# A change to a kernel

A Trainium2 kernel in raw Bass. Each change is traced through the code before it is run; then its result is given, and at the end why.

## The inputs

From the reference program:

~~~python
kernel_name = 'mk_gnn_preln_d1_gnn_r8_e1dc40'
_drawn_inputs = setup_inputs
def setup_inputs(seed: int=0):
    np.random.seed(seed)
    _w = jnp.asarray
    def _rec_inputs():
        import jax
        import jax.numpy as jnp
        _gk = jax.random.key(seed)
        x = -0.000202 + 1 * jax.random.normal(jax.random.fold_in(_gk, 1), (12500, 128), jnp.float32)
        src = jax.random.randint(jax.random.fold_in(_gk, 2), (200000,), 0, 12500, jnp.int32)
        dst = jax.random.randint(jax.random.fold_in(_gk, 3), (200000,), 0, 12500, jnp.int32)
        _o = jnp.argsort(dst, stable=True)
        src = src[_o]
        dst = dst[_o]
        edge_attr_128 = -8.16379e-05 + 0.999858 * jax.random.normal(jax.random.fold_in(_gk, 12), (200000, 128), jnp.float32)
        edge_weight = jax.random.uniform(jax.random.fold_in(_gk, 13), (200000,), jnp.float32, 0.0, 0.999998)
        return (x, src, dst, edge_attr_128, edge_weight)
    x, src, dst, edge_attr_128, edge_weight = _rec_inputs()
    def _L0_gnn_setup():
        import jax, jax.numpy as jnp
        import numpy as np
        N_NODES = 6250
        N_EDGES = 100000
        D = 128
        EPS = 1e-12
        key = jax.random.key(seed)
        ks = jax.random.split(key, 12)
        s = 1.0 / np.sqrt(D)
        return {'node_features': jax.random.normal(ks[0], (N_NODES, D), jnp.float32), 'edge_features': jax.random.normal(ks[1], (N_EDGES, D), jnp.float32), 'src': jax.random.randint(ks[2], (N_EDGES,), 0, N_NODES, jnp.int32), 'dst': jax.random.randint(ks[3], (N_EDGES,), 0, N_NODES, jnp.int32), 'edge_weight_raw': jax.random.uniform(ks[4], (N_EDGES,), jnp.float32), 'W_pool': jax.random.normal(ks[5], (D, D), jnp.float32) * s, 'b_pool': jnp.zeros((D,), jnp.float32), 'W1_self': jax.random.normal(ks[6], (D, D), jnp.float32) * s, 'W1_neigh': jax.random.normal(ks[7], (D, D), jnp.float32) * s, 'b1': jnp.zeros((D,), jnp.float32), 'W2_self': jax.random.normal(ks[8], (D, D), jnp.float32) * s, 'W2_neigh': jax.random.normal(ks[9], (D, D), jnp.float32) * s, 'b2': jnp.zeros((D,), jnp.float32)}
    _L0_gnn_all = _L0_gnn_setup()
    _L0_gnn_in = {k: v for k, v in _L0_gnn_all.items() if k in ('W_pool', 'b_pool', 'W1_self', 'W1_neigh', 'b1', 'W2_self', 'W2_neigh', 'b2')}
    del _L0_gnn_all
    return {'x': x, 'src': src, 'dst': dst, 'edge_attr_128': edge_attr_128, 'edge_weight': edge_weight, 'L0_gnn_W_pool': _L0_gnn_in['W_pool'], 'L0_gnn_b_pool': _L0_gnn_in['b_pool'], 'L0_gnn_W1_self': _L0_gnn_in['W1_self'], 'L0_gnn_W1_neigh': _L0_gnn_in['W1_neigh'], 'L0_gnn_b1': _L0_gnn_in['b1'], 'L0_gnn_W2_self': _L0_gnn_in['W2_self'], 'L0_gnn_W2_neigh': _L0_gnn_in['W2_neigh'], 'L0_gnn_b2': _L0_gnn_in['b2']}
def setup_inputs(seed=0):
    import zlib
    import numpy as np
    out = dict(_drawn_inputs(seed))
    spreads = {'L0_gnn_b_pool': (0.0, 0.8), 'L0_gnn_b1': (0.0, 0.8), 'L0_gnn_b2': (0.0, 0.1)}
    factors = {'edge_weight': 8.0, 'L0_gnn_W_pool': 8.0, 'L0_gnn_W1_neigh': 8.0, 'L0_gnn_W2_neigh': 8.0}
    for name, (base, spread) in spreads.items():
        noise = np.random.default_rng([zlib.crc32(name.encode()), seed]).standard_normal(out[name].shape)
        drawn = base * np.exp(spread * noise) if base else spread * noise
        out[name] = jnp.asarray(drawn.astype(out[name].dtype))
    for name, factor in factors.items():
        out[name] = (out[name] * factor).astype(out[name].dtype)
    return out
~~~

## The kernel

This version passes the check below. Parts that the changes do not touch are left out, as marked.

~~~python
from contextlib import ExitStack
import concourse.bass as bass
from concourse import mybir
P = 128
D = 128
N = 12500
E = 200000
NT = 98
NP = NT * P
TS = 1563
EP = TS * P
T = 16
NB = (TS + T - 1) // T
# ... lines 14 to 19 stand in the diff
K = 88
LOADS = [1, 1, 2, 4, 5, 6, 6]
# ... lines 22 to 31 stand in the diff
ACT = mybir.ActivationFunctionType
F32 = mybir.dt.float32
BF16 = mybir.dt.bfloat16
I32 = mybir.dt.int32
def tiles_of(g):
    if g >= NGR:
        return range(NGR * GT + (g - NGR) * GT, NGR * GT + (g - NGR + 1) * GT)
    return range(g * GT, min(g * GT + GT, NT))
def steps_of(b):
    return range(b * T, min(b * T + T, TS))
def hist_of(b):
    return [k for k in (2 * (b - H0), 2 * (b - H0) + 1) if 0 <= k < NB]
def build(nc, x, src, dstx, ew, w_pool, b_pool, w1s, w1n, b1, w2s, w2n, b2, out):
    feat = nc.dram_tensor("feat_tab", (NP, D), F32).ap()
    htab = nc.dram_tensor("h_tab", (NP, D), F32).ap()
    scan1 = nc.dram_tensor("scan1", (EP, RW), F32).ap()
    scan2 = nc.dram_tensor("scan2", (EP, D), F32).ap()
    with ExitStack() as ctx:
        def sb(name, shape, dt=F32):
            return ctx.enter_context(nc.sbuf_tensor(name, shape, dt))
        def ps(name, shape, dt=F32):
            return ctx.enter_context(nc.psum_tensor(name, shape, dt))
        def sem(name):
            return ctx.enter_context(nc.semaphore(name))
        A = sb("A", [P, NT, D])
        G = sb("G", [P, NG, D])
        S = sb("S", [P, NS, T, RW])
        TMP = S[:, NS - 1, :, :].rearrange("p t d -> p (t d)")[:, 0:TS]
        SRC = sb("SRC", [P, TS], I32)
        nh, nl = T * NT, T * P
        CP = sb("CP", [P, nh + nl])
        CUR = CP[:, 0:TS].bitcast(I32)
        PRV = CP[:, nh:nh + TS].bitcast(I32)
        HI = CP[:, 0:nh].bitcast(BF16).rearrange("p (k t n) -> p k t n", k=2, t=T)
        LO = CP[:, nh:nh + nl].bitcast(BF16).rearrange("p (k t n) -> p k t n", k=2, t=T)
        EW = sb("EW", [P, TS])
        M = sb("M", [P, TS])
        C = sb("C", [P, TS])
        WS = sb("WS", [P, TS])
        HB = sb("HB", [P, TS], BF16)
        LB = sb("LB", [P, TS], BF16)
        U = sb("U", [P, K * D])
        XR = U[:, :].rearrange("p (k d) -> p k d", d=D)
        at = [0]
        def part(*shape):
            n = 1
            for k in shape:
                n *= k
            at[0] += n
            assert at[0] <= K * D
            v = U[:, at[0] - n:at[0]]
            return v.rearrange("p (a b c) -> p a b c", b=shape[1], c=shape[2])
        NR = part(NRS, GT, RW)
        NTT = part(2, GT, P)
        RST = part(3, GT, D)
        X = part(3, GT, D)
        BB = sb("BB", [P, D])
        F = sb("F", [P, 3, GT, D])
        FR = sb("FR", [P, RW])
        CX = sb("CX", [P, P + 1])
        W = sb("W", [P, 5, D])
        BR = sb("BR", [1, 2, D])
        ident = sb("ident", [P, P])
# ... lines 95 to 101 stand in the diff
        cnt = sb("cnt", [P, 1])
        q = sb("q", [P, 1], I32)
        ac = sb("ac", [P, 1])
        eqf = sb("eqf", [P, 1])
        dg = sb("dg", [P, 2, P])
        abc = sb("abc", [P, P])
        cbc = sb("cbc", [P, P])
        cwx = sb("cwx", [P, P + 1])
# ... lines 110 to 115 stand in the diff
        rstd = sb("rstd", [P, NGX * GT])
        nmr = sb("nmr", [P, NGX * GT])
        deg = sb("deg", [P, NT])
        tot = sb("tot", [P, NT])
        inc = sb("inc", [P, NT])
        ef = sb("ef", [P, NT])
        eidx = sb("eidx", [P, NT], I32)
        has = sb("has", [P, NT])
        rdeg = sb("rdeg", [P, NT])
        sc1 = sb("sc1", [P, NT])
        sc2 = sb("sc2", [P, NT])
        ss = sb("ss", [P, NT])
        nr = sb("nr", [P, NT])
        rn = sb("rn", [P, NT])
        pT = [ps(f"pT{i}", [P, GT, P]) for i in range(2)]
        pM = [ps(f"pM{i}", [P, GT, D]) for i in range(2)]
        pH = ps("pH", [P, 512])
        pR = [ps(f"pR{i}", [P, 512]) for i in range(2)]
        pC = ps("pC", [P, 512])
        s_w = sem("s_w")
        s_b = sem("s_b")
        s_bb = sem("s_bb")
        s_srcx = sem("s_srcx")
        s_src = sem("s_src")
        s_dst = sem("s_dst")
        s_ew = sem("s_ew")
        s_cst = sem("s_cst")
        s_x = [sem(f"s_x{i}") for i in range(len(LOADS))]
        s_add = sem("s_add")
        s_var = sem("s_var")
        s_sq = sem("s_sq")
        s_st = sem("s_st")
        s_norm = sem("s_norm")
        s_tp = sem("s_tp")
        s_h0 = sem("s_h0")
        s_pm = sem("s_pm")
        s_feat = sem("s_feat")
        s_fst = [sem(f"s_fst{i}") for i in range(3)]
        s_v = sem("s_v")
        s_dg = sem("s_dg")
# ... lines 156 to 164 stand in the diff
        s_hc = sem("s_hc")
        s_cum = sem("s_cum")
        s_e = sem("s_e")
        s_rp = sem("s_rp")
        s_rc = sem("s_rc")
        s_lt = sem("s_lt")
        s_cx = sem("s_cx")
        s_cp = sem("s_cp")
        s_fg = sem("s_fg")
        s_ff = sem("s_ff")
        s_fs = sem("s_fs")
        s_n = [sem(f"s_n{i}") for i in range(NRS * GT)]
        s_sc = sem("s_sc")
        s_mt = sem("s_mt")
        s_nt = sem("s_nt")
        s_mm = sem("s_mm")
        s_rst = sem("s_rst")
        s_ssq = sem("s_ssq")
        s_nsq = sem("s_nsq")
        s_rn = sem("s_rn")
        s_hn = sem("s_hn")
        s_hst = [sem(f"s_hst{i}") for i in range(3)]
        s_qt = sem("s_qt")
        s_qh = sem("s_qh")
        s_qp = sem("s_qp")
        s_qc = sem("s_qc")
        s_x2 = [sem(f"s_xx{i}") for i in range(3)]
        s_y = sem("s_y")
        s_ost = [sem(f"s_ost{i}") for i in range(3)]
        def rows(tab, g):
            n = len(tiles_of(g))
            return tab[g * GT * P:(g * GT + n) * P, :].rearrange("(j p) d -> p j d", p=P)
        def uses(slot, n, of):
            return len(range(slot, of, n))
        def all_done(eng, sems, of, times=1):
            for i, s in enumerate(sems):
                eng.wait_ge(s, 16 * uses(i, len(sems), of) * times)
# ... lines 202 to 207 stand in the diff
            return A[:, g * GT:g * GT + len(tiles_of(g)), :]
        def turned(g):
            return F[:, g % 3, :, :] if g >= NGR else raw(g)
        def projected(g):
            return raw(g) if g >= NGR else F[:, g % 3, 0:len(tiles_of(g)), :]
# ... lines 213 to 219 stand in the diff
        @block.sync
        def _(sp):
            def load_x(g):
                sp.dma_start(X[:, g % 3, 0:len(tiles_of(g)), :], rows(x, g)).then_inc(s_x2[g % 3], 16)
            sp.dma_start(SRC[:, 0:K], src[:, 0:K]).then_inc(s_srcx, 16)
            g = 0
            for i, n in enumerate(LOADS):
                a, c = g * GT, min((g + n) * GT, NT)
                sp.dma_start(A[:, a:c, :], x[a * P:c * P, :].rearrange("(j p) d -> p j d", p=P)).then_inc(s_x[i], 16)
                g += n
                if i == 1:
                    sp.dma_start(W[:, 0, :], w_pool).then_inc(s_w, 16)
                    sp.dma_start(BB[:, :], b_pool.rearrange("(a d) -> a d", a=1).to_broadcast([P, D])).then_inc(s_bb, 16)
                if i == 3:
                    sp.dma_start(SRC[:, K:TS], src[:, K:TS]).then_inc(s_src, 16)
                    sp.dma_start(CUR[:, :], dstx[1:EP + 1].rearrange("(p t) -> p t", p=P)).then_inc(s_dst, 16)
                    sp.dma_start(PRV[:, :], dstx[0:EP].rearrange("(p t) -> p t", p=P)).then_inc(s_dst, 16)
                    sp.dma_start(EW[:, :], ew.rearrange("(p t) -> p t", p=P)).then_inc(s_ew, 16)
            for i, b in enumerate((b1, b2)):
                sp.dma_start(BR[:, i, :], b.rearrange("(a d) -> a d", a=1)).then_inc(s_b, 16)
            for i, w in enumerate((w1s, w1n, w2s, w2n)):
                sp.dma_start(W[:, i + 1, :], w).then_inc(s_b, 16)
            for g in range(NGR):
                sp.wait_ge(s_feat, g + 1)
                sp.dma_start(rows(feat, g), F[:, g % 3, 0:len(tiles_of(g)), :]).then_inc(s_fst[g % 3], 16)
            def store_blocks(phase):
                w = RW if phase == 0 else D
                tab = (scan1 if phase == 0 else scan2).rearrange("(p t) d -> p t d", p=P)
                for b in range(NB):
                    r = steps_of(b)
                    sp.wait_ge(s_cmb, phase * TS + r[-1] + 1)
                    if phase == 0:
                        sp.wait_ge(s_wc, b + 1)
                    sp.dma_start(tab[:, r[0]:r[-1] + 1, :], S[:, b % NS, 0:len(r), 0:w])\
                        .then_inc(s_sst[b % NS], 16)
            store_blocks(0)
            for g in range(NGR):
                sp.wait_ge(s_hn, g + 1)
                sp.dma_start(rows(htab, g), A[:, g * GT:g * GT + len(tiles_of(g)), :])\
# ... lines 259 to 262 left out
            for g in range(NGR):
                sp.wait_ge(s_y, g + 1)
                sp.dma_start(rows(out, g), F[:, g % 3, 0:len(tiles_of(g)), :]).then_inc(s_ost[g % 3], 16)
                if g + 3 < NGR:
                    load_x(g + 3)
            all_done(sp, s_ost, NGR)
        @block.gpsimd
        def _(pool):
            pool.memset(ident[:, :], 0.0).then_inc(s_cst, 1)
            pool.memset(ones[:, :], 1.0).then_inc(s_cst, 1)
            pool.memset(upper[:, :], 1.0).then_inc(s_cst, 1)
            pool.iota(iot[:, :], pattern=[[1, P]], base=0, channel_multiplier=0).then_inc(s_cst, 1)
            pool.iota(qi[:, :], pattern=[[0, 1]], base=-1, channel_multiplier=TS).then_inc(s_cst, 1)
            pool.wait_ge(s_cst, 5)
            pool.affine_select(out=ident[:, :], in_=ident[:, :], compare_op=ALU.not_equal, fill=1.0,
                               base=0, pattern=[[1, P]], channel_multiplier=-1).then_inc(s_cst, 1)
            pool.affine_select(out=upper[:, :], in_=upper[:, :], compare_op=ALU.is_ge, fill=0.0,
                               base=0, pattern=[[1, P]], channel_multiplier=-1).then_inc(s_cst, 1)
            def gather(dst, table, idx, s):
                pool.indirect_dma_start(out=dst, out_offset=None, in_=table,
                                        in_offset=bass.IndirectOffsetOnAxis(ap=idx, axis=0)).then_inc(s, 16)
# ... lines 284 to 296 stand in the diff
                tab = (scan1, scan2)[phase]
                w = (RW, D)[phase]
                all_done(pool, s_sst, NB, phase + 1)
                if phase == 0:
                    pool.wait_ge(s_q, 1)
                gather(FR[:, 0:w], tab, q[:, 0:1], s_fg)
                pool.wait_ge(s_ff, phase + 1)
                pool.indirect_dma_start(out=tab, out_offset=bass.IndirectOffsetOnAxis(ap=q[:, 0:1], axis=0),
                                        in_=FR[:, 0:w], in_offset=None).then_inc(s_fs, 16)
                pool.wait_ge(s_fs, 16 * (phase + 1))
            def node_rows(phase):
                tab = (scan1, scan2)[phase]
                w = (RW, D)[phase]
                if phase == 0:
                    pool.wait_ge(s_e, 1)
                for j in range(NT):
# ... lines 313 to 324 stand in the diff
            fix_runs(0)
            node_rows(0)
            all_done(pool, s_hst, NGR)
            edge_phase(1)
            fix_runs(1)
            node_rows(1)
        @block.scalar
        def _(act):
            def deviation(g):
                r = tiles_of(g)
                act.wait_ge(s_var, g + 1)
                act.activation(sd[:, r[0]:r[-1] + 1], mv[:, r[0]:r[-1] + 1, 1], ACT.Sqrt,
                               bias=eps5[:, 0:1]).then_inc(s_sq, 1)
            def normalise(g):
                act.wait_ge(s_st, g + 1)
                for j in tiles_of(g):
                    v = raw(g)[:, j % GT, :]
                    ins = act.activation(v, v, ACT.Relu, scale=rstd[:, j:j + 1], bias=nmr[:, j:j + 1])
                ins.then_inc(s_norm, 1)
            def rectify(g):
                act.wait_ge(s_add, g + 1)
                act.activation(projected(g), projected(g), ACT.Relu).then_inc(s_feat, 1)
            act.wait_ge(s_v, 1)
            for i in range(NGR + 3):
                if i < NGR:
                    deviation(i)
                if 0 <= i - 1 < NGR:
# ... lines 352 to 370 stand in the diff
                    deviation(NGR + b)
                if 0 <= b - 1 < NGX - NGR:
# ... lines 373 to 395 stand in the diff
                act.wait_ge(s_qt, b + 1)
                act.activation(NTT[:, 0, b % 2, :], pR[0][:, 0:P], ACT.Copy).then_inc(s_qh, 1)
                if b == 0:
                    all_done(act, s_hst, NGR)
                act.wait_ge(s_qp, b + 1)
                act.activation(A[:, b, :], pR[1][:, 0:D], ACT.Copy).then_inc(s_qc, 1)
        @block.vector
        def _(dve):
            chain = [0]
            def link(ins):
# ... lines 406 to 411 stand in the diff
                for j in tiles_of(g):
                    ins = dve.bn_stats(st6[:, g % 2, j % GT, :], raw(g)[:, j % GT, :])
                link(ins)
                for j in tiles_of(g):
                    ins = dve.bn_aggr(mv[:, j, :], st6[:, g % 2, j % GT, :])
                ins.then_inc(s_var, 1)
            def scales(g):
                r = tiles_of(g)
                c = slice(r[0], r[-1] + 1)
                dve.wait_ge(s_sq, g + 1)
                link(dve.reciprocal(rstd[:, c], sd[:, c]))
                dve.scalar_tensor_tensor(out=nmr[:, c], in0=mv[:, c, 0], scalar=-1.0, in1=rstd[:, c],
                                         op0=ALU.mult, op1=ALU.mult).then_inc(s_st, 1)
            def turn(g):
                dve.wait_ge(s_tp, g + 1)
                if g == NGR:
# ... lines 428 to 440 stand in the diff
                if i < NGR:
                    stats(i)
                if 0 <= i - 1 < NGR:
                    scales(i - 1)
                if 0 <= i - 2 < NGR:
                    turn(i - 2)
                if 0 <= i - 3 < NGR:
# ... lines 448 to 457 stand in the diff
                dve.tensor_tensor(eqf[:, :], TMP[:, 0:1], TMP[:, TS - 1:TS], ALU.is_equal)
                link(dve.tensor_scalar(WS[:, :], TMP[:, :], TMP[:, 0:1], None, ALU.is_equal, ALU.add,
                                       accum_out=cnt[:, :]))
                link(dve.tensor_tensor(ac[:, :], eqf[:, :], M[:, 0:1], ALU.mult))
                dve.tensor_tensor(q[:, :], qb[:, :], cnt[:, :], ALU.add).then_inc(s_q, 1)
                link(dve.tensor_tensor_scan(TMP[:, :], M[:, :], EW[:, :], 0.0, ALU.mult, ALU.add))
                dve.tensor_scalar(dg[:, 0, :], ident[:, :], ac[:, 0:1], None, ALU.mult)
                dve.tensor_scalar(dg[:, 1, :], ident[:, :], TMP[:, TS - 1:TS], None, ALU.mult).then_inc(s_dg, 1)
# ... lines 466 to 492 stand in the diff
                dve.wait_ge(s_cmb, phase * TS + t)
                prev = S[:, (t - 1) // T % NS, (t - 1) % T, 0:D]
                if phase == 0:
                    ins = dve.scalar_tensor_tensor(out=o, in0=prev, scalar=C[:, t:t + 1], in1=g,
                                                   op0=ALU.add, op1=ALU.max)
                else:
                    ins = dve.scalar_tensor_tensor(out=o, in0=prev, scalar=M[:, t:t + 1], in1=g,
                                                   op0=ALU.mult, op1=ALU.add)
                ins.then_inc(s_cmb, 1)
            def one_hots(k):
                r = steps_of(k)
                n = len(r)
                if k >= 2:
# ... lines 506 to 514 stand in the diff
                dve.tensor_copy(deg[:, :], pH[:, 0:NT]).then_inc(s_hc, 1)
                dve.wait_ge(s_hc, 1)
                dve.tensor_scalar(has[:, :], deg[:, :], 1.0, None, ALU.min)
# ... lines 518 to 524 stand in the diff
                link(dve.tensor_tensor(inc[:, :], ef[:, :], pC[:, 256:256 + NT], ALU.add))
                dve.tensor_scalar(eidx[:, :], inc[:, :], 0.0, None, ALU.max).then_inc(s_e, 1)
            def carry(phase):
                w = (abc, cbc)[phase == 0]
                dve.wait_ge(s_lt, phase + 1)
                dve.tensor_tensor_scan(CX[:, 1:P + 1], w[:, :], pC[:, 0:P], 0.0,
                                       (ALU.mult, ALU.add)[phase == 0],
                                       (ALU.add, ALU.max)[phase == 0]).then_inc(s_cx, 1)
                dve.wait_ge(s_cp, phase + 1)
                link(dve.tensor_scalar(scr[:, :], pC[:, P:2 * P], (M, C)[phase == 0][:, 0:1], None,
                                       (ALU.mult, ALU.add)[phase == 0]))
                dve.wait_ge(s_fg, 16 * (phase + 1))
                dve.tensor_tensor(FR[:, 0:D], FR[:, 0:D], scr[:, :],
                                  (ALU.add, ALU.max)[phase == 0]).then_inc(s_ff, 1)
            for b in range(NB):
                for t in steps_of(b):
# ... lines 541 to 548 stand in the diff
                    run_ends()
                if b < NGX - NGR:
                    stats(NGR + b)
                if 0 <= b - 1 < NGX - NGR:
                    scales(NGR + b - 1)
                if 0 <= b - 2 < NGX - NGR:
                    turn(NGR + b - 2)
                if 0 <= b - 3 < NGX - NGR:
# ... lines 557 to 628 stand in the diff
                ins = pe.matmul(o, lhs, W[:, w, :], start=True, stop=b is None)
                if b is not None:
                    ins = pe.matmul(o, ones[0:1, :], BR[:, b, :], start=False, stop=True)
                return ins
# ... lines 633 to 648 stand in the diff
            for i in range(NGR + 1):
                if i < NGR:
                    turn(i)
                if i >= 1:
                    pool_features(i - 1)
            pe.wait_ge(s_b, 96)
            def histogram(k):
                pe.wait_ge(s_oh, k + 1)
                r = steps_of(k)
                for i, t in enumerate(r):
                    ins = pe.matmul(pH[:, 0:NT], LO[:, k % 2, i, :], HI[:, k % 2, i, :],
                                    start=(t == 0), stop=(t == TS - 1))
                ins.then_inc(s_hist, 1)
            for b in range(NB):
                if b >= 2:
                    pe.wait_ge(s_rc, b - 1)
                project(pR[b % 2][:, 0:D], A[:, b, :], 1, 0).then_inc(s_rp, 1)
                if b == 1:
                    pe.wait_ge(s_dg, 1)
                    pe.matmul(pC[:, 0:P], ones[:, :], dg[:, 0, :], start=True, stop=True)
                    pe.matmul(pC[:, P:2 * P], ones[:, :], dg[:, 1, :], start=True, stop=True).then_inc(s_bc, 1)
                if 0 <= b - 2 < NGX - NGR:
                    turn(NGR + b - 2)
                if 0 <= b - 3 < NGX - NGR:
                    pool_features(NGR + b - 3)
                for k in hist_of(b):
                    histogram(k)
# ... lines 676 to 682 stand in the diff
                last = TS - 1
                pe.transpose(pC[:, 0:P], S[:, last // T % NS, last % T, 0:D], ident[:, :]).then_inc(s_lt, 1)
# ... lines 685 to 709 stand in the diff
            for b in range(NB):
                pe.wait_ge(s_cmb, TS + steps_of(b)[0])
                if b >= 1:
                    pe.wait_ge(s_qh, b)
                pe.transpose(pR[0][:, 0:P], A[:, b, :], ident[:, :]).then_inc(s_qt, 1)
                pe.wait_ge(s_qh, b + 1)
                if b >= 1:
                    pe.wait_ge(s_qc, b)
                project(pR[1][:, 0:D], NTT[:, 0, b % 2, :], 3, 1).then_inc(s_qp, 1)
            carry(1)
            node_stage(1, s_y)
_NAMES = ["x", "src", "dstx", "ew", "w_pool", "b_pool", "w1s", "w1n", "b1", "w2s", "w2n", "b2"]
def kernel(x, src, dst, edge_attr_128, edge_weight, L0_gnn_W_pool, L0_gnn_b_pool, L0_gnn_W1_self,
           L0_gnn_W1_neigh, L0_gnn_b1, L0_gnn_W2_self, L0_gnn_W2_neigh, L0_gnn_b2):
    import numpy as np
    import concourse.bacc as bacc
    from concourse.bass_utils import run_bass_kernel_spmd
    def filled(a, before, n, value):
        a = np.asarray(a)
        o = np.full((n,) + a.shape[1:], value, a.dtype)
# ... lines 730 to 733 left out
    order = sorted(range(TS), key=column)
    srcs = filled(src, 0, EP, 0).reshape(P, TS)[:, order]
# ... lines 736 to 744 left out
    out = nc.dram_tensor("out_0", (NP, D), F32, kind="ExternalOutput").ap()
# ... lines 746 to 748 left out
~~~

## The check

Each version is built for the chip and then run in the instruction-level simulator with its race detector on. The run must end, and the outputs must be finite and agree with the reference within bounds. A version can fail by a data race, a semaphore race, a deadlock, NaN or inf, wrong values, a read of memory that it has not written, or a refusal by the build. The simulator fills memory that was never written with NaN and refuses most reads of bytes that still belong to an earlier tile.

## Change 1, to the kernel above

~~~diff
--- before.py
+++ after.py
@@ -14,6 +14,7 @@
 GT = 4
 NGR = (NT + GT - 1) // GT
 NG = 16
+NX = 32
 NS = 3
 RW = D + 1
 NRS = 3
@@ -22,10 +23,12 @@
 NGX = NGR + K // GT
 XAT = {320 + 8 * i: i for i in range(K)}
 SEQ = [t for t in range(TS) if t not in XAT]
-AT = {t: K + n for n, t in enumerate(SEQ)}
+AT = {t: n for n, t in enumerate(SEQ)}
 H0 = 30
+def slot_of(phase, t):
+    return len(SEQ) + t if phase else AT.get(t)
 def column(t):
-    return XAT[t] if t in XAT else AT[t]
+    return XAT[t] if t in XAT else K + AT[t]
 NEG = -1.0e38
 TINY = 1e-12
 ALU = mybir.AluOpType
@@ -95,7 +98,6 @@
         upper = sb("upper", [P, P])
         ones = sb("ones", [P, P])
         iot = sb("iot", [P, P], I32)
-        iob = sb("iob", [P, P], BF16)
         qi = sb("qi", [P, 1], I32)
         qb = sb("qb", [P, 1])
         qf = sb("qf", [P, 1])
@@ -110,6 +112,7 @@
         cw1 = sb("cw1", [P, 1])
         scr = sb("scr", [P, P])
         eps5 = sb("eps5", [P, 1])
+        neg = sb("neg", [P, 1])
         st6 = sb("st6", [P, 2, GT, 6])
         mv = sb("mv", [P, NGX * GT, 2])
         sd = sb("sd", [P, NGX * GT])
@@ -156,9 +159,14 @@
         s_bc = sem("s_bc")
         s_q = sem("s_q")
         s_g = [sem(f"s_g{i}") for i in range(NG)]
+        s_xg = [sem(f"s_xg{i}") for i in range(NX)]
         s_mul = sem("s_mul")
         s_cmb = sem("s_cmb")
         s_wc = sem("s_wc")
+        s_ws = sem("s_ws")
+        s_hl = sem("s_hl")
+        s_m = sem("s_m")
+        s_c = sem("s_c")
         s_sst = [sem(f"s_sst{i}") for i in range(NS)]
         s_oh = sem("s_oh")
         s_hist = sem("s_hist")
@@ -202,6 +210,11 @@
         def arrived(eng, sems, i, of=0):
             n = len(sems)
             eng.wait_ge(sems[i % n], 16 * (uses(i % n, n, of) + i // n + 1))
+        iota_ps = pC[:, 384:512]
+        def bank(g):
+            return g % 2 if g < NGR else 0
+        def scaled(t):
+            return (pT, pM)[t // 4 % 2][1][:, t % 4, :]
         def raw(g):
             if g >= NGR:
                 return XR[:, (g - NGR) * GT:(g - NGR + 1) * GT, :]
@@ -213,7 +226,7 @@
         def raw_arrived(eng, g):
             if g >= NGR:
                 for i in range((g - NGR) * GT, (g - NGR + 1) * GT):
-                    arrived(eng, s_g, i)
+                    arrived(eng, s_xg, i)
             else:
                 eng.wait_ge(s_x[max(i for i in range(len(LOADS)) if sum(LOADS[:i]) <= g)], 16)
         block = ctx.enter_context(nc.Block())
@@ -284,13 +297,11 @@
             def edge_phase(phase):
                 table = (feat, htab)[phase]
                 for t in range(TS) if phase else SEQ:
-                    n = TS + t if phase else AT[t]
+                    n = slot_of(phase, t)
                     if phase:
-                        pool.wait_ge(s_cmb, TS + t - NG + 1)
-                    elif n - NG >= K:
-                        pool.wait_ge(s_cmb, SEQ[n - NG - K] + 1)
-                    else:
-                        pool.wait_ge(s_g[n % NG], 16 * (n // NG))
+                        pool.wait_ge(s_mul, (TS + t - NG if t >= NG else SEQ[t - NG]) + 1)
+                    elif n >= NG:
+                        pool.wait_ge(s_mul, SEQ[n - NG] + 1)
                     c = column(t)
                     gather(G[:, n % NG, :], table, SRC[:, c:c + 1], s_g[n % NG])
             def fix_runs(phase):
@@ -313,12 +324,14 @@
                     g = j // GT
                     if j % GT == 0 and g >= NRS:
                         pool.wait_ge(s_mt, phase * NGR + g - NRS + 1)
+                        if phase == 0:
+                            pool.wait_ge(s_sc, g - NRS + 1)
                     gather(NR[:, g % NRS, j % GT, 0:w], tab, eidx[:, j:j + 1], s_n[j % (NRS * GT)])
             pool.wait_ge(s_srcx, 16)
             for t, i in XAT.items():
-                if i >= NG:
-                    pool.wait_ge(s_g[i % NG], 16 * (i // NG))
-                gather(XR[:, i, :], x, SRC[:, i:i + 1], s_g[i % NG])
+                if i >= NX:
+                    pool.wait_ge(s_xg[i % NX], 16 * (i // NX))
+                gather(XR[:, i, :], x, SRC[:, i:i + 1], s_xg[i % NX])
             pool.wait_ge(s_src, 16)
             all_done(pool, s_fst, NGR)
             edge_phase(0)
@@ -352,19 +365,34 @@
                     normalise(i - 1)
                 if 0 <= i - 3 < NGR:
                     rectify(i - 3)
+                if i == 13:
+                    act.wait_ge(s_m, 1)
+                    act.activation(C[:, :], M[:, :], ACT.Identity, scale=-NEG, bias=neg[:, 0:1]).then_inc(s_c, 1)
             def multiply(phase, t):
-                n = TS + t if phase else AT.get(t)
+                n = slot_of(phase, t)
                 if n is None:
                     act.wait_ge(s_feat, NGR + XAT[t] // GT + 1)
                     v = XR[:, XAT[t], :]
                 else:
                     arrived(act, s_g, n)
                     v = G[:, n % NG, :]
-                act.activation(v, v, ACT.Copy, scale=EW[:, t:t + 1]).then_inc(s_mul, 1)
+                if t % 4 == 0 and (phase or t >= 8):
+                    act.wait_ge(s_cmb, phase * TS + max(t - 4, 0))
+                act.activation(scaled(t), v, ACT.Copy, scale=EW[:, t:t + 1]).then_inc(s_mul, 1)
             act.wait_ge(s_ew, 16)
+            act.wait_ge(s_h0, NGR)
             for b in range(NB):
-                for t in steps_of(b):
+                r = steps_of(b)
+                for t in r:
                     multiply(0, t)
+                if b == 0:
+                    act.wait_ge(s_ws, 1)
+                if b >= NS:
+                    arrived(act, s_sst, b - NS)
+                act.activation(S[:, b % NS, 0:len(r), D], WS[:, r[0]:r[-1] + 1], ACT.Copy).then_inc(s_wc, 1)
+                if b == 1:
+                    act.activation(HB[:, :], PRV, ACT.Copy)
+                    act.activation(LB[:, :], CUR, ACT.Copy).then_inc(s_hl, 1)
                 act.wait_ge(s_rp, b + 1)
                 act.activation(A[:, b, :], pR[b % 2][:, 0:D], ACT.Copy).then_inc(s_rc, 1)
                 if b < NGX - NGR:
@@ -373,23 +401,21 @@
                     normalise(NGR + b - 1)
                 if 0 <= b - 3 < NGX - NGR:
                     rectify(NGR + b - 3)
-            for i in range(NGR + 1):
-                if i < NGR:
-                    r = tiles_of(i)
-                    act.wait_ge(s_rst, i + 1)
-                    for j in r:
-                        ins = act.activation(F[:, i % 3, j % GT, :], RST[:, i % 3, j % GT, :], ACT.Square,
-                                             accum_out=ss[:, j:j + 1])
-                    ins.then_inc(s_ssq, 1)
-                    act.wait_ge(s_ssq, i + 1)
-                    act.activation(nr[:, r[0]:r[-1] + 1], ss[:, r[0]:r[-1] + 1], ACT.Sqrt).then_inc(s_nsq, 1)
-                g = i - 1
-                if g >= 0:
-                    act.wait_ge(s_rn, g + 1)
-                    for j in tiles_of(g):
-                        ins = act.activation(A[:, j, :], RST[:, g % 3, j % GT, :], ACT.Relu,
-                                             scale=rn[:, j:j + 1])
-                    ins.then_inc(s_hn, 1)
+            for g in range(NGR):
+                r = tiles_of(g)
+                act.wait_ge(s_rst, g + 1)
+                for j in r:
+                    ins = act.activation(F[:, g % 3, j % GT, :], RST[:, g % 3, j % GT, :], ACT.Square,
+                                         accum_out=ss[:, j:j + 1])
+                ins.then_inc(s_ssq, 1)
+                act.wait_ge(s_ssq, g + 1)
+                act.activation(nr[:, r[0]:r[-1] + 1], ss[:, r[0]:r[-1] + 1], ACT.Sqrt).then_inc(s_nsq, 1)
+                act.wait_ge(s_rn, g + 1)
+                for j in r:
+                    ins = act.activation(A[:, j, :], RST[:, g % 3, j % GT, :], ACT.Relu,
+                                         scale=rn[:, j:j + 1])
+                ins.then_inc(s_hn, 1)
+            act.wait_ge(s_nt, NGR)
             for b in range(NB):
                 for t in steps_of(b):
                     multiply(1, t)
@@ -406,6 +432,7 @@
                 chain[0] += 1
                 ins.then_inc(s_v, 1)
                 dve.wait_ge(s_v, chain[0])
+            dve.memset(neg[:, :], NEG)
             link(dve.memset(eps5[:, :], 1e-5))
             def stats(g):
                 raw_arrived(dve, g)
@@ -428,13 +455,13 @@
                     all_done(dve, s_fst, NGR)
                 if g >= NGR + 3:
                     dve.wait_ge(s_pm, g - 2)
-                dve.tensor_copy(turned(g), pT[g % 2][:, 0:len(tiles_of(g)), :]).then_inc(s_h0, 1)
+                dve.tensor_copy(turned(g), pT[bank(g)][:, 0:len(tiles_of(g)), :]).then_inc(s_h0, 1)
             def add_bias(g):
                 dve.wait_ge(s_pm, g + 1)
                 if 3 <= g < NGR:
                     arrived(dve, s_fst, g - 3)
                 n = len(tiles_of(g))
-                dve.tensor_tensor(projected(g), pM[g % 2][:, 0:n, :],
+                dve.tensor_tensor(projected(g), pM[bank(g)][:, 0:n, :],
                                   BB[:, :].unsqueeze(1).to_broadcast([P, n, D]), ALU.add).then_inc(s_add, 1)
             dve.wait_ge(s_bb, 16)
             for i in range(NGR + 3):
@@ -448,10 +475,10 @@
                     add_bias(i - 3)
                 if i == 12:
                     dve.wait_ge(s_dst, 32)
-                    link(dve.tensor_tensor(M[:, :], CUR[:, :], PRV[:, :], ALU.is_equal))
-                    link(dve.tensor_scalar(C[:, :], M[:, :], -NEG, NEG, ALU.mult, ALU.add))
+                    dve.tensor_tensor(M[:, :], CUR[:, :], PRV[:, :], ALU.is_equal).then_inc(s_m, 1)
             dve.wait_ge(s_ew, 16)
             dve.wait_ge(s_cst, 7)
+            dve.wait_ge(s_c, 1)
             def prelude():
                 dve.tensor_copy(TMP[:, :], CUR[:, :])
                 link(dve.tensor_copy(qb[:, :], qi[:, :]))
@@ -466,27 +493,26 @@
                 dve.memset(CX[:, 0:1], 0.0)
                 dve.memset(cwx[:, 0:1], 0.0)
                 dve.tensor_scalar(PRV[:, :], CUR[:, :], 7, None, ALU.logical_shift_right)
-                link(dve.tensor_copy(iob[:, :], iot[:, :]))
-                dve.tensor_copy(HB[:, :], PRV[:, :])
+                link(dve.tensor_copy(iota_ps, iot[:, :]))
                 dve.wait_ge(s_bc, 1)
                 link(dve.tensor_copy(abc[:, :], pC[:, 0:P]))
                 link(dve.tensor_scalar(cbc[:, :], abc[:, :], -NEG, NEG, ALU.mult, ALU.add))
                 link(dve.tensor_tensor_scan(cwx[:, 1:P + 1], abc[:, :], pC[:, P:2 * P], 0.0, ALU.mult, ALU.add))
                 link(dve.tensor_tensor(scr[:, :], cwx[:, 0:P], ident[:, :], ALU.mult))
                 link(dve.tensor_reduce(cw1[:, :], scr[:, :], mybir.AxisListType.X, ALU.add))
-                link(dve.tensor_tensor_scan(WS[:, :], M[:, :], EW[:, :], cw1[:, 0:1], ALU.mult, ALU.add))
-                link(dve.tensor_scalar(CUR[:, :], CUR[:, :], 127, None, ALU.bitwise_and))
-                link(dve.tensor_copy(LB[:, :], CUR[:, :]))
+                dve.tensor_scalar(CUR[:, :], CUR[:, :], 127, None, ALU.bitwise_and)
+                dve.tensor_tensor_scan(WS[:, :], M[:, :], EW[:, :], cw1[:, 0:1], ALU.mult,
+                                       ALU.add).then_inc(s_ws, 1)
             def combine(phase, t):
                 b, i = t // T, t % T
-                n = TS + t if phase else AT.get(t)
-                g = XR[:, XAT[t], :] if n is None else G[:, n % NG, :]
+                g = scaled(t)
                 o = S[:, b % NS, i, 0:D]
                 if i == 0 and b >= NS:
                     arrived(dve, s_sst, b - NS, phase * NB)
                 elif i == 0 and phase:
                     dve.wait_ge(s_sst[b], 16 * uses(b, NS, NB))
-                dve.wait_ge(s_mul, phase * TS + t + 1)
+                if t % 4 == 0:
+                    dve.wait_ge(s_mul, phase * TS + min(t + 4, TS))
                 if t == 0:
                     dve.tensor_copy(o, g).then_inc(s_cmb, 1)
                     return
@@ -506,9 +532,9 @@
                     dve.wait_ge(s_hist, k - 1)
                 c = slice(r[0], r[-1] + 1)
                 dve.tensor_tensor(HI[:, k % 2, 0:n, :], HB[:, c].unsqueeze(2).to_broadcast([P, n, NT]),
-                                  iob[:, 0:NT].unsqueeze(1).to_broadcast([P, n, NT]), ALU.is_equal)
+                                  iota_ps[:, 0:NT].unsqueeze(1).to_broadcast([P, n, NT]), ALU.is_equal)
                 dve.tensor_tensor(LO[:, k % 2, 0:n, :], LB[:, c].unsqueeze(2).to_broadcast([P, n, P]),
-                                  iob[:, :].unsqueeze(1).to_broadcast([P, n, P]),
+                                  iota_ps.unsqueeze(1).to_broadcast([P, n, P]),
                                   ALU.is_equal).then_inc(s_oh, 1)
             def run_ends():
                 dve.wait_ge(s_hist, NB)
@@ -518,7 +544,7 @@
                 link(dve.tensor_scalar(ef[:, :], deg[:, :], 1.0, None, ALU.max))
                 link(dve.reciprocal(rdeg[:, :], ef[:, :]))
                 dve.wait_ge(s_cum, 1)
-                link(dve.tensor_copy(tot[:, :], pC[:, 384:384 + NT]))
+                link(dve.tensor_copy(tot[:, :], pC[:, 0:NT]))
                 link(dve.tensor_tensor_scan(inc[:, :], ones[:, 0:NT], tot[:, :], 0.0, ALU.mult, ALU.add))
                 link(dve.scalar_tensor_tensor(out=ef[:, :], in0=inc[:, :], scalar=-1.0, in1=tot[:, :],
                                               op0=ALU.add, op1=ALU.subtract))
@@ -541,8 +567,8 @@
                     combine(0, t)
                 if b == 0:
                     prelude()
-                r = steps_of(b)
-                dve.tensor_copy(S[:, b % NS, 0:len(r), D], WS[:, r[0]:r[-1] + 1]).then_inc(s_wc, 1)
+                if b == H0 - 1:
+                    dve.wait_ge(s_hl, 1)
                 for k in hist_of(b):
                     one_hots(k)
                 if b == H0 + NB // 2 + 1:
@@ -557,72 +583,58 @@
                     add_bias(NGR + b - 3)
             carry(0)
             dve.wait_ge(s_rc, NB)
-            def scale_rows(phase, g):
+            def node_scales(g):
                 r = tiles_of(g)
                 c = slice(r[0], r[-1] + 1)
-                n = len(r)
                 for j in r:
-                    arrived(dve, s_n, j, phase * NT)
-                if phase == 0:
-                    link(dve.tensor_scalar(sc2[:, c], NR[:, g % NRS, 0:n, D], TINY, None, ALU.max))
-                    link(dve.reciprocal(sc1[:, c], sc2[:, c]))
-                    link(dve.tensor_tensor(sc1[:, c], sc1[:, c], has[:, c], ALU.mult))
-                    dve.tensor_tensor(sc2[:, c], sc1[:, c], rdeg[:, c], ALU.mult)
-                sc = (sc1, sc2)[phase]
-                for j in r:
-                    ins = dve.tensor_scalar(NR[:, g % NRS, j % GT, 0:D], NR[:, g % NRS, j % GT, 0:D],
-                                            sc[:, j:j + 1], None, ALU.mult)
-                ins.then_inc(s_sc, 1)
+                    arrived(dve, s_n, j)
+                link(dve.tensor_scalar(sc2[:, c], NR[:, g % NRS, 0:len(r), D], TINY, None, ALU.max))
+                link(dve.reciprocal(sc1[:, c], sc2[:, c]))
+                link(dve.tensor_tensor(sc1[:, c], sc1[:, c], has[:, c], ALU.mult))
+                dve.tensor_tensor(sc2[:, c], sc1[:, c], rdeg[:, c], ALU.mult).then_inc(s_sc, 1)
             def copy_rows(phase, g):
                 n = len(tiles_of(g))
-                k = phase * NGR + g
-                dve.wait_ge(s_mt, k + 1)
-                if g >= 2:
-                    dve.wait_ge(s_mm, k - 1)
+                dve.wait_ge(s_mt, phase * NGR + g + 1)
                 dve.tensor_copy(NTT[:, g % 2, 0:n, :], pT[g % 2][:, 0:n, :]).then_inc(s_nt, 1)
-            for i in range(NGR + 3):
-                if i < NGR:
-                    scale_rows(0, i)
-                g = i - 1
-                if 0 <= g < NGR:
-                    copy_rows(0, g)
-                g = i - 2
-                if 0 <= g < NGR:
-                    n = len(tiles_of(g))
-                    dve.wait_ge(s_mm, g + 1)
+            def add_scaled(phase, g, to):
+                dve.wait_ge(s_mm, phase * NGR + g + 1)
+                for j in tiles_of(g):
+                    ins = dve.scalar_tensor_tensor(out=to[:, j % GT, :], in0=pM[g % 2][:, j % GT, :],
+                                                   scalar=(sc1, sc2)[phase][:, j:j + 1], in1=A[:, j, :],
+                                                   op0=ALU.mult, op1=ALU.add)
+                return ins
+            for i in range(NGR + 1):
+                if i >= 1:
+                    g = i - 1
                     if g >= 3:
                         dve.wait_ge(s_hn, g - 2)
-                    dve.tensor_tensor(RST[:, g % 3, 0:n, :], pM[g % 2][:, 0:n, :],
-                                      A[:, g * GT:g * GT + n, :], ALU.add).then_inc(s_rst, 1)
-                g = i - 3
-                if 0 <= g < NGR:
-                    r = tiles_of(g)
+                    add_scaled(0, g, RST[:, g % 3, :, :]).then_inc(s_rst, 1)
+                if i < NGR:
+                    node_scales(i)
+                    copy_rows(0, i)
+                if i >= 1:
+                    r = tiles_of(i - 1)
                     c = slice(r[0], r[-1] + 1)
-                    dve.wait_ge(s_nsq, g + 1)
+                    dve.wait_ge(s_nsq, i)
                     link(dve.tensor_scalar(nr[:, c], nr[:, c], TINY, None, ALU.max))
                     dve.reciprocal(rn[:, c], nr[:, c]).then_inc(s_rn, 1)
             for t in range(TS):
                 combine(1, t)
             carry(1)
             dve.wait_ge(s_qc, NB)
-            for i in range(NGR + 2):
-                if i < NGR:
-                    scale_rows(1, i)
-                g = i - 1
-                if 0 <= g < NGR:
-                    copy_rows(1, g)
-                g = i - 2
-                if 0 <= g < NGR:
+            for i in range(NGR + 1):
+                if i >= 1:
+                    g = i - 1
                     n = len(tiles_of(g))
-                    dve.wait_ge(s_mm, NGR + g + 1)
-                    link(dve.tensor_tensor(RST[:, g % 3, 0:n, :], pM[g % 2][:, 0:n, :],
-                                           A[:, g * GT:g * GT + n, :], ALU.add))
+                    link(add_scaled(1, g, pM[g % 2]))
                     arrived(dve, s_x2, g)
                     if g >= 3:
                         arrived(dve, s_ost, g - 3)
-                    dve.scalar_tensor_tensor(out=F[:, g % 3, 0:n, :], in0=RST[:, g % 3, 0:n, :], scalar=0.0,
+                    dve.scalar_tensor_tensor(out=F[:, g % 3, 0:n, :], in0=pM[g % 2][:, 0:n, :], scalar=0.0,
                                              in1=X[:, g % 3, 0:n, :], op0=ALU.max,
                                              op1=ALU.add).then_inc(s_y, 1)
+                if i < NGR:
+                    copy_rows(1, i)
         @block.tensor
         def _(pe):
             def project(o, lhs, w, b):
@@ -633,16 +645,16 @@
             def turn(g):
                 pe.wait_ge(s_norm, g + 1)
                 if g >= 2:
-                    pe.wait_ge(s_h0, g - 1)
+                    pe.wait_ge(s_h0, g - 1 if g < NGR else g)
                 for j in tiles_of(g):
-                    ins = pe.transpose(pT[g % 2][:, j % GT, :], raw(g)[:, j % GT, :], ident[:, :])
+                    ins = pe.transpose(pT[bank(g)][:, j % GT, :], raw(g)[:, j % GT, :], ident[:, :])
                 ins.then_inc(s_tp, 1)
             def pool_features(g):
                 pe.wait_ge(s_h0, g + 1)
                 if g >= 2:
-                    pe.wait_ge(s_add, g - 1)
+                    pe.wait_ge(s_add, g - 1 if g < NGR else g)
                 for j in tiles_of(g):
-                    ins = project(pM[g % 2][:, j % GT, :], turned(g)[:, j % GT, :], 0, None)
+                    ins = project(pM[bank(g)][:, j % GT, :], turned(g)[:, j % GT, :], 0, None)
                 ins.then_inc(s_pm, 1)
             pe.wait_ge(s_cst, 7)
             pe.wait_ge(s_w, 16)
@@ -676,7 +688,7 @@
                 if b == H0 + NB // 2 + 1:
                     pe.wait_ge(s_hc, 1)
                     pe.matmul(pC[:, 256:256 + NT], upper[:, :], deg[:, :], start=True, stop=True)
-                    pe.matmul(pC[:, 384:384 + NT], ones[:, :], deg[:, :], start=True,
+                    pe.matmul(pC[:, 0:NT], ones[:, :], deg[:, :], start=True,
                               stop=True).then_inc(s_cum, 1)
             def carry(phase):
                 pe.wait_ge(s_cmb, (phase + 1) * TS)
@@ -685,25 +697,18 @@
                 pe.wait_ge(s_cx, phase + 1)
                 pe.transpose(pC[:, P:2 * P], CX[:, 0:P], ident[:, :]).then_inc(s_cp, 1)
             def node_stage(phase, read):
-                for i in range(NGR + 1):
-                    if i < NGR:
-                        k = phase * NGR + i
-                        pe.wait_ge(s_sc, k + 1)
-                        if k >= 2:
-                            pe.wait_ge(s_nt, k - 1)
-                        for j in tiles_of(i):
-                            ins = pe.transpose(pT[i % 2][:, j % GT, :], NR[:, i % NRS, j % GT, 0:D],
-                                               ident[:, :])
-                        ins.then_inc(s_mt, 1)
-                    g = i - 1
-                    if g >= 0:
-                        pe.wait_ge(s_nt, phase * NGR + g + 1)
-                        if g >= 2:
-                            pe.wait_ge(read, g - 1)
-                        for j in tiles_of(g):
-                            ins = project(pM[g % 2][:, j % GT, :], NTT[:, g % 2, j % GT, :],
-                                          (2, 4)[phase], None)
-                        ins.then_inc(s_mm, 1)
+                for g in range(NGR):
+                    k = phase * NGR + g
+                    for j in tiles_of(g):
+                        arrived(pe, s_n, j, phase * NT)
+                        ins = pe.transpose(pT[g % 2][:, j % GT, :], NR[:, g % NRS, j % GT, 0:D], ident[:, :])
+                    ins.then_inc(s_mt, 1)
+                    pe.wait_ge(s_nt, k + 1)
+                    if g >= 2:
+                        pe.wait_ge(read, g - 1)
+                    for j in tiles_of(g):
+                        ins = project(pM[g % 2][:, j % GT, :], NTT[:, g % 2, j % GT, :], (2, 4)[phase], None)
+                    ins.then_inc(s_mm, 1)
             carry(0)
             node_stage(0, s_rst)
             pe.wait_ge(s_hn, NGR)
~~~

### Trace

1. Hunks, in order.
- Constants: `NX = 32`; `AT` counts from 0; `slot_of` gives `len(SEQ) + t` in phase 1; `column` re-adds `K`.
- `iob` removed; `neg` and semaphores `s_xg`, `s_ws`, `s_hl`, `s_m`, `s_c` added.
- `iota_ps = pC[:, 384:512]`; `bank(g)` is 0 for g ≥ NGR; `scaled(t)` lies in `pT[1]` or `pM[1]`; `raw_arrived` uses `s_xg`.
- Pool: `G` slots guarded by `s_mul`; `NR` reuse also waits `s_sc` in phase 0; `XR` gathers on `s_xg`.
- ACT: computes `C`; `multiply` writes PSUM; takes over the `WS`, `HB`, `LB` copies; new waits `s_h0`, `s_ws`, `s_nt`; norm loop unpipelined.
- DVE: `neg` memset; `bank`; `M` raises `s_m`; wait `s_c`; `prelude` writes `iota_ps`, raises `s_ws`; `combine` reads `scaled`; `one_hots` read `iota_ps`; `tot` from `pC[:, 0:NT]`; wait `s_hl`; `node_scales`, `add_scaled`; `copy_rows` loses its `s_mm` wait.
- PE: `bank` with tighter waits; totals matmul moved to `pC[:, 0:NT]`; `node_stage` waits `s_n` itself.

2. Numbers. NGR = 25, NB = 98, NGX = 47, len(SEQ) = 1563 − 88 = 1475. `pC` is 512 fp32, one bank. `column` returns the old values.

3. Are `G` slots reused too early? Phase 0, n = 16 waits `s_mul ≥ SEQ[0]+1 = 1`: multiply 0 has read slot 0, and `combine` no longer reads `G`. Phase 1, t = 0: n = 1475, slot 3, waits `SEQ[-16]+1`; `SEQ[-16]` is index 1459, slot 3. t = 16 waits 1564, multiply(1,0). `arrived(act, s_g, 1475)` asks 16·93, and indices 3, 19, …, 1475 are 93 gathers. Sound.

4. `XR` gathers: i = 32 waits `s_xg[0] ≥ 16`, so one DMA is in flight per semaphore. `stats(25)` runs after DVE block 0 and waits 16 on slots 0–3. Pool issued all 88 gathers before `edge_phase(0)`, and i = 32 followed the wait for the first 16, so a value of 16 means gather 0 landed.

5. Do ACT writes and DVE reads of `scaled` share a bank? t = 0–3 use `pT[1]`, 4–7 `pM[1]`, 8–11 `pT[1]`. At t = 8 ACT waits `s_cmb ≥ 4`, so combines 0–3 are finished. DVE at t = 4 waits `s_mul ≥ 8`. Last group: t = 1560 waits `min(1564, 1563)`, met by the final multiply. Phase 1: t = 0 and 4 wait 1563, t = 8 waits 1567. The engines alternate banks; closed.

6. Is PE finished with `pT[1]`, `pM[1]` at the first multiply? `act.wait_ge(s_h0, NGR)` covers the DVE read of `pT[1]` for g = 23; ACT's own `rectify(23)` waited `s_add ≥ 24`, covering `pM[1]`. Extra groups use bank 0: PE `turn(25)` waits `s_h0 ≥ 25`, `pool_features(25)` waits `s_add ≥ 25`. Before phase 1, `act.wait_ge(s_nt, NGR)` covers `pT[1]`, and `s_rst ≥ 25` covers `pM[1]`. PE's `node_stage` follows `carry`, which waits for all combines. No overlap.

7. `C`: `M·1e38 − 1e38` gives 0 or NEG as before. `neg` is written before `link(dve.memset(eps5...))`, and ACT waits `s_v ≥ 1`. `s_m` comes at DVE i = 12, which needs only ACT steps up to i = 11 and `rectify(6)` through `s_fst`; no cycle. DVE waits `s_c` before `combine` reads `C`.

8. Can `s_ws` deadlock? ACT does multiplies 0–15, then waits `s_ws`. `prelude` needs `s_bc`, raised by PE at b = 1 after `s_dg`; b = 1 has no `s_rc` wait. The chain resolves. ACT's write of `S[:, b % NS, 0:len(r), D]` waits `s_sst` for b ≥ 3; for b = 2 it lands in `TMP`, whose readers all precede `s_ws`.

9. `HB`, `LB`: ACT reads `PRV`, `CUR` at b = 1, after `s_ws`. The shift of `PRV` is followed by a `link`; the unlinked `bitwise_and` on `CUR` precedes the scan that raises `s_ws` on the FIFO DVE queue. `HI`, `LO` overlay those bytes from b = 30, after `dve.wait_ge(s_hl, 1)` at b = 29. Values up to 127 are exact in bf16.

10. Who else touches the `pC` bank when `iota_ps` is written? PE at b = 1:
`pe.wait_ge(s_dg, 1)`, then `pe.matmul(pC[:, 0:P], ...)` and `pe.matmul(pC[:, P:2 * P], ...).then_inc(s_bc, 1)`.
DVE in `prelude`: raises `s_dg`, issues two memsets and the shift of `PRV`, then `link(dve.tensor_copy(iota_ps, iot[:, :]))`, and only afterwards `dve.wait_ge(s_bc, 1)`. PE waits on nothing that DVE raises after the iota copy, and DVE waits on nothing from PE between `s_dg` and the copy. Both start from the same `s_dg` increment. The matmuls write columns 0–255, the copy columns 384–511, one bank, all 128 partitions. The Trainium skill, PSUM — Partial Sum Buffer, states that two engines on one bank × quadrant collide even at disjoint columns, and that guarding must go by bank, not by address. The old copy wrote `iob` in SBUF, so the conflict is new. This is an unordered PE write against a DVE write in one bank.

11. Later uses of `pC`. `hist_of(78)` gives k = 96, 97, the last. PE's cumulative matmuls at b = 30 + 49 + 1 = 80 wait `s_hc`, raised in `run_ends` after `s_hist ≥ NB`, hence after every `one_hots`. `tot` reads columns 0–97, which the moved matmul writes, after `s_cum`. `abc` was copied long before. Closed.

12. Node stage, phase 0. PE waits `s_n` per tile, so `NR` has landed. `pT[g % 2]` reuse: PE waited `s_nt ≥ k` on the previous trip, covering copy g−2. The removed `s_mm` wait: DVE runs `add_scaled(i−1)`, waiting `s_mm ≥ i`, before `copy_rows(i)`, so project i−2 has read `NTT`. `sc1` is linked before `add_scaled`. Order per trip: ACT g needs `s_rst ≥ g+1` (DVE i = g+1 start), DVE then waits `s_nsq ≥ i`, ACT waits `s_rn`; acyclic. Pool at g = 3 waits `s_mt ≥ 1` and `s_sc ≥ 1`, both reachable. Scaling rows after the projection equals scaling before, since `sc` is per node row.

13. Node stage, phase 1. `add_scaled(1, g, pM[g % 2])` has one PSUM tensor input and an fp32 PSUM output, both legal. Transposes into `pT[0]` at g = 0 follow phase-0 copies. `pe.wait_ge(read, g - 1)` on `s_y` frees `pM[g % 2]`. At i = 1, `add_scaled(1, 0)` waits `s_mm ≥ 26`, which also covers `NTT` reuse. The NTT and `F` waits in lines 259–262 are left out.

14. Weighing. Counts, slot reuse and waits close in steps 3–9 and 11–13. The one open fault is step 10: the DVE write of `iota_ps` and PE's two matmuls into `pC` have no semaphore between them in either direction, on every schedule, and are met in block 0 of phase 0. The forecast is a data race reported as a PSUM bank conflict; a pass remains possible only if disjoint columns of one bank go unflagged.

Verdict before the run: it fails with a data race (chance of passing: 22 in 100).

### Result

The version failed with a data race.

~~~text
PsumBankConflict: PSUM bank conflict (core 0): PE WRITE(pC) and the earlier DVE WRITE(pC) both use PSUM bank 7, partitions 0-31, and nothing orders them: the earlier instruction is DVE instruction #328 and engine PE is only synchronized with DVE instructions through #324.
Prior Instruction I-22968 : DVE TensorCopy out=[dt.float32@pC_set+384:[[512, 128], [1, 128]]] in=[dt.int32@iot_set:[[128, 128], [1, 128]]]  update:S[s_v]++1
Current Instruction I-32124 :  PE Matmult wait:S[s_dg]>=1 out=[dt.float32@pC_set:[[512, 128], [1, 128]]] in=[dt.float32@dg_set:[[256, 128], [1, 128]], dt.float32@ones_set:[[128, 128], [1, 128]]] start_tensor_calc=True stop_tensor_calc=True tile_size=(128, 128) tile_position=(0, 0) 
~~~

## Trying a fix

Step 10 found this fault: PE `Matmult` I-32124 waits only `s_dg`, which synchronizes PE through DVE #324, while DVE #328, I-22968, copies `iot` to `pC+384` in bank 7 before waiting `s_bc`. The copy can follow that wait.

~~~diff
--- before.py
+++ after.py
@@ -494,6 +494,6 @@
                 dve.memset(cwx[:, 0:1], 0.0)
                 dve.tensor_scalar(PRV[:, :], CUR[:, :], 7, None, ALU.logical_shift_right)
+                dve.wait_ge(s_bc, 1)
                 link(dve.tensor_copy(iota_ps, iot[:, :]))
-                dve.wait_ge(s_bc, 1)
                 link(dve.tensor_copy(abc[:, :], pC[:, 0:P]))
                 link(dve.tensor_scalar(cbc[:, :], abc[:, :], -NEG, NEG, ALU.mult, ALU.add))
~~~

Both PE matmuls finish before `s_bc` lets DVE write `iota_ps`. PE's next `pC` writes wait `s_hc`, which follows the copy and every `one_hots`. No count or allocation changes, and PE's increment of `s_bc` never needed the copy, so no cycle appears. The link still precedes the later reads. The remaining risk is a second fault hidden behind this one, in the PSUM handovers, the node stages or the left-out lines. Chance of passing: 85 in 100.

The patched version passed the check.

The passing run confirms that ordering the `iota_ps` copy after `s_bc` is enough for the check; the patched version was not run on a chip. The patch cures the fault by ordering the two engines' writes. It keeps the rest of the change. The copy, with its `link`, could instead stand before the second `dg` write, which raises `s_dg`.

## Why change 1 failed

The rule comes from the Trainium skill, PSUM — Partial Sum Buffer: two engines may not touch one bank × quadrant at once, even at disjoint columns. Before the change the iota row was `iob` in SBUF, which PE never touched, so its place ahead of `dve.wait_ge(s_bc, 1)` did no harm.

On a chip the result could go wrong when the writes overlap: that page reports error 1004 and colliding VectorE writes mostly dropped, which would corrupt the iota row and the histogram (not run).

The trace in hindsight. Step 10 decided it: it named the copy, PE's matmuls behind the same increment, and the bank rule. The doubt in step 14, whether disjoint columns of one bank are flagged, is settled: they are. The patched version differs from the failing one only in the order of the copy and the wait on `s_bc`, and the copy keeps its `link`, so the check found no second fault in what steps 3–9 and 11–13 covered. Step 13 was wrong that the waits for `NTT` and `F` are in the left-out lines 259–262. Those lines stand in the SP block, and the waits that guard the DVE writes are printed: `dve.wait_ge(s_qc, NB)` before the phase-1 node loop, and `arrived(dve, s_ost, g - 3)` for the reuse of `F`.

To carry over. When a constant or scratch buffer moves from SBUF into spare columns of an existing PSUM tensor, list every other engine's access to that bank in the same 32-partition quadrants and check that a semaphore orders each against the new access, in one direction or the other, since disjoint columns give no protection.
